# A change to a kernel

A Trainium2 kernel in raw Bass. Each change is traced through the code before it is run; then its result is given, and at the end why.

## The inputs

The reference program's inputs, by name, type and shape:

~~~text
L0_attn_x: float32 [16, 256, 128]
L0_attn_Wq: float32 [128, 128]
L0_attn_Wk: float32 [128, 128]
L0_attn_Wv: float32 [128, 128]
L0_attn_Wbeta: float32 [128, 4]
L0_attn_Wo: float32 [128, 128]
L0_attn_g_norm: float32 [32]
L0_ffn_W_r: float32 [128, 128]
L0_ffn_W_k: float32 [128, 128]
L0_ffn_W_v: float32 [128, 128]
L0_ffn_mu_r: float32 [128]
L0_ffn_mu_k: float32 [128]
L1_attn_Wq: float32 [8, 16, 128, 64]
L1_attn_bq: float32 [8, 16, 64]
L1_attn_Wk: float32 [8, 16, 128, 64]
L1_attn_bk: float32 [8, 16, 64]
L1_attn_Wv: float32 [8, 16, 128, 64]
L1_attn_bv: float32 [8, 16, 64]
L1_attn_Wo: float32 [8, 1024, 128]
L1_attn_bo: float32 [8, 128]
L1_attn_ln1_s: float32 [8, 128]
L1_attn_ln1_b: float32 [8, 128]
L1_attn_W1: float32 [8, 128, 512]
L1_attn_b1: float32 [8, 512]
L1_attn_W2: float32 [8, 512, 128]
L1_attn_b2: float32 [8, 128]
L1_attn_ln2_s: float32 [8, 128]
L1_attn_ln2_b: float32 [8, 128]
L1_ffn_weight: float32 [128, 128]
L1_ffn_ln_gamma: float32 [128]
L1_ffn_ln_beta: float32 [128]
L2_attn_Wq: float32 [128, 128]
L2_attn_bq: float32 [128]
L2_attn_Wk: float32 [128, 128]
L2_attn_bk: float32 [128]
L2_attn_Wv: float32 [128, 128]
L2_attn_bv: float32 [128]
L2_ffn_wi_w: float32 [512, 128]
L2_ffn_wo_w: float32 [128, 512]
L2_ffn_lora_As: float32 [8, 16, 128]
L2_ffn_lora_Bs: float32 [8, 512, 16]
L2_ffn_top_k_indices: int32 [2]
L2_ffn_top_k_values: float32 [2]
L3_attn_Wq: float32 [128, 128]
L3_attn_bq: float32 [128]
L3_attn_Wk: float32 [128, 128]
L3_attn_bk: float32 [128]
L3_attn_Wv: float32 [128, 128]
L3_attn_bv: float32 [128]
L3_attn_Wpos: float32 [128, 128]
L3_attn_Wout: float32 [128, 128]
L3_attn_bout: float32 [128]
L3_attn_u_bias: float32 [16, 8]
L3_attn_v_bias: float32 [16, 8]
L3_attn_ln_gamma: float32 [128]
L3_attn_ln_beta: float32 [128]
L3_ffn_w_gate: float32 [352, 128]
L3_ffn_w_up: float32 [352, 128]
L3_ffn_w_down: float32 [128, 352]
~~~

## The kernel

This version passes the check below. Parts that the changes do not touch are left out, as marked.

~~~python
import math
from contextlib import ExitStack
import concourse.bass as bass
import numpy as np
from concourse import mybir
F32 = mybir.dt.float32
I32 = mybir.dt.int32
ALU = mybir.AluOpType
ACT = mybir.ActivationFunctionType
AX = mybir.AxisListType
P = 128
B, T, D = 16, 256, 128
QT = 4
GT = QT * P
G = B * T // GT
NQ = GT // T
# ... lines 17 to 59 left out
class Ev:
    def __init__(self, ctx, nc, name, per=1, credit=0):
        self.sem, self.per, self.credit = ctx.enter_context(nc.semaphore(name)), per, credit
    def wait(self, eng, t, k=None):
        eng.wait_ge(self.sem, t * self.per + ((self.per if k is None else k) + self.credit))
    def wait_free(self, eng, t, k=None):
        eng.wait_ge(self.sem, t * self.per + (self.per if k is None else k))
    def grant(self, eng):
        eng.sem_inc(self.sem, self.credit)
def over_groups(eng, parts, gate=None, opening=None):
    most = max(lag for lag, _ in parts)
    first = most + most % 2
    def slot(s):
        if s == most and gate:
            gate()
        for lag, fn in parts:
            if 0 <= s - lag < G:
                fn(s - lag, (s - lag) % 2)
    if opening:
        opening()
    for s in range(first):
        slot(s)
    if most == first and gate:
        gate()
    with eng.Fori(0, (G - first) // 2) as j:
        if opening:
            opening()
        for v in range(2):
            for lag, fn in parts:
                fn(2 * j + (first + v - lag), (first + v - lag) % 2)
    for s in range(G, G + most):
        slot(s)
def over_layers(eng, layers, parts_of, hooks, opening=lambda: None):
    def slot(parts, s, low, high):
        for lag, fn in parts:
            if low <= s - lag < high:
                fn(s - lag, (s - lag) % 2)
    def one_layer(layer, low):
# ... lines 98 to 103 left out
        with eng.Fori(0, (G - 2) // 2) as j:
            opening()
            for v in range(2):
                for lag, fn in parts:
                    fn(2 * j + (2 + v - lag), (v - lag) % 2)
# ... lines 109 to 116 left out
def macaron(nc, A, out, stages=STAGES):
    ctx = ExitStack()
    with ctx:
# ... lines 120 to 143 left out
        bank = ctx.enter_context(nc.psum_tensor("bank", [P, 8, 512], F32))
# ... lines 145 to 166 left out
        x_written = ev("x_written", credit=2, by="vector")
# ... lines 168 to 174 left out
        def second_ln(n, eps, rep, apply_scale=None):
            def stats_dve(g, u):
# ... lines 177 to 193 left out
            def apply_dve(g, u):
# ... lines 195 to 206 left out
            return stats_dve, rstd_pool, apply_dve, transpose_pe
        def ln_steps(n, eps, src=None):
            def t(g):
                return g + n * G
            def stats_dve(g, u):
                if n:
                    x_written.wait(nc.vector, t(g) - G)
# ... lines 214 to 229 left out
            def apply_dve(g, u):
# ... lines 231 to 242 left out
            def copy_act(g, u):
# ... lines 244 to 247 left out
            return stats_dve, rstd_pool, apply_dve, transpose_pe, copy_act
        programs = {"tensor": [], "vector": [], "scalar": [], "gpsimd": [], "sync": []}
        def gate(eng, n):
            if n:
                return lambda: x_written.wait(eng, n * G - 1)
            return None
# ... lines 254 to 284 left out
        def ffn0(n, rep):
            stats_dve, rstd_pool, apply_dve, transpose_pe, copy_act = ln_steps(n, 1e-5)
# ... lines 287 to 316 left out
            def add_dve(g, u):
# ... lines 318 to 324 left out
                nc.vector.scalar_tensor_tensor(tiles(g), rv, 0.5, tiles(g), ALU.mult, ALU.add)\
                    .then_inc(x_written.sem, 1)
            programs["vector"].append(lambda e: over_groups(e, [(0, stats_dve), (1, apply_dve), (3, add_dve)]))
            programs["gpsimd"].append(lambda e: over_groups(e, [(0, rstd_pool)]))
            programs["tensor"].append(lambda e: over_groups(e, [(0, transpose_pe), (1, rk_pe), (2, v_pe)], gate(e, n)))
            programs["scalar"].append(lambda e: over_groups(e, [(0, copy_act), (1, act)], gate(e, n)))
# ... lines 331 to 383 left out
        def ffn1(n, rep):
            stats_dve, rstd_pool, apply_dve, _, _ = ln_steps(n, 1e-5)
# ... lines 386 to 421 left out
            def product_pe(g, u):
                s = g + rep * G
                f1_quant.wait(nc.tensor, s)
                x_written.wait_free(nc.tensor, g + n * G)
# ... lines 426 to 429 left out
            def add_dve(g, u):
                f1_psum.wait(nc.vector, g + rep * G)
                nc.vector.scalar_tensor_tensor(tiles(g), bank[:, 2 + u, :].rearrange("p (q d) -> p q d", q=QT),
                                               f1_s[:, 4:5], tiles(g), ALU.mult, ALU.add)\
                    .then_inc(x_written.sem, 1)
            programs["vector"] += [
                lambda e: over_groups(e, [(0, stats_dve), (1, apply_dve), (1, stats2_dve), (2, apply2_dve),
                                          (3, max_dve)]),
                scale_dve,
                lambda e: over_groups(e, [(0, quant_dve), (2, add_dve)])]
            programs["gpsimd"] += [lambda e: over_groups(e, [(0, rstd_pool), (1, rstd2_pool)]), scale_pool]
            programs["tensor"] += [lambda e: over_groups(e, [(0, transpose_pe)]),
                                   lambda e: over_groups(e, [(0, product_pe)], gate(e, n))]
            programs["scalar"].append(lambda e: over_groups(e, [(0, affine_act)], gate(e, n)))
# ... lines 444 to 498 left out
        def ffn2(n, rep):
            stats_dve, rstd_pool, apply_dve, transpose_pe, copy_act = ln_steps(n, 1e-5)
            def up_pe(g, u):
# ... lines 502 to 527 left out
            def down_pe(g, u):
                s = g + rep * G
                f2_sum.wait(nc.tensor, s)
                x_written.wait_free(nc.tensor, g + n * G)
# ... lines 532 to 537 left out
            def add_dve(g, u):
                f2_psum.wait(nc.vector, g + rep * G)
                nc.vector.scalar_tensor_tensor(tiles(g), bank[:, 6 + u, :].rearrange("p (q d) -> p q d", q=QT),
                                               0.5, tiles(g), ALU.mult, ALU.add).then_inc(x_written.sem, 1)
            programs["vector"].append(lambda e: over_groups(
                e, [(0, stats_dve), (1, apply_dve), (2, relu_dve), (3, add_dve)]))
            programs["gpsimd"].append(lambda e: over_groups(e, [(0, rstd_pool)]))
            programs["tensor"].append(lambda e: over_groups(
                e, [(0, transpose_pe), (1, up_pe), (2, down_pe)], gate(e, n)))
            programs["scalar"].append(lambda e: over_groups(e, [(0, copy_act), (1, relu_act)], gate(e, n)))
# ... lines 548 to 608 left out
                        dve.wait_ge(f3_wstep, k)
            prepare_first.append(ffn3_weights_dve)
        def ffn3(n, rep):
            stats_dve, rstd_pool, apply_dve, _, copy_act = ln_steps(n, 1e-5)
            def quant_x_dve(g, u):
                s = g + rep * G
                ln_applied.wait(nc.vector, g + n * G)
                nb = QT * D // BLOCK
                steps = fp4_steps(xn[:, u, :, :].rearrange("p q d -> p (q d)"),
                                  f3_xq[:, u, :, :].rearrange("p q d -> p (q d)"),
                                  f3_scale[:, 0:nb], f3_inv[:, 0:nb], f3_v[:, 0:QT * D], f3_m[:, 0:QT * D], nb)
                for i, step in enumerate(steps):
                    step().then_inc(f3_xstep.sem, 1)
                    f3_xstep.wait(nc.vector, s, i + 1)
            def transpose_pe(g, u):
                f3_xstep.wait(nc.tensor, g + rep * G)
                xt_ready.wait_free(nc.tensor, g + n * G)
                for q in range(QT):
                    last = nc.tensor.transpose(bank[:, u, q * P:(q + 1) * P], f3_xq[:, u, q, :], ident)
                last.then_inc(xt_psum.sem, 1)
# ... lines 629 to 634 stand in the diff
                    nc.tensor.matmul(bank[:, 3 + 2 * (q % 2), 0:FF3], xT_tile(u, q), wuT[:], start=True, stop=True)\
# ... lines 636 to 641 stand in the diff
                        .then_inc(f3_act.sem, 1)
            def quant_h_dve(g, u):
                s = g + rep * G
                for q in range(QT):
                    f3_act.wait(nc.vector, s, q + 1)
                    nc.vector.tensor_tensor(f3_h[:, q, :], f3_silu[:, q % 2, :], bank[:, 3 + 2 * (q % 2), 0:FF3],
                                            ALU.mult).then_inc(f3_mul.sem, 1)
                f3_mul.wait(nc.vector, s)
                f3_turned.wait_free(nc.vector, s)
                steps = fp4_steps(f3_h[:].rearrange("p q f -> p (q f)"),
                                  f3_hq[:, u, :, :].rearrange("p q f -> p (q f)"),
                                  f3_scale[:], f3_inv[:], f3_v[:], f3_m[:], NBH)
                for i, step in enumerate(steps):
                    step().then_inc(f3_hstep.sem, 1)
                    f3_hstep.wait(nc.vector, s, i + 1)
            def down_pe(g, u):
                s = g + rep * G
                t = g + n * G
                f3_hstep.wait(nc.tensor, s)
                for i, (r0, rows) in enumerate(F3B):
                    f3_copied.wait_free(nc.tensor, s, i + 1)
                    if i == 0:
                        x_written.wait(nc.tensor, t - 1)
# ... lines 665 to 667 left out
                    last.then_inc(f3_turned.sem, 1)
                f3_copied.wait(nc.tensor, s)
                for q in range(QT):
                    for i, (r0, rows) in enumerate(F3B):
                        last = nc.tensor.matmul(bank[:, 7, q * D:(q + 1) * D],
                                                f3_hT[0:rows, u, i, q * P:(q + 1) * P], wdT[0:rows, i, :],
                                                start=(i == 0), stop=(i == len(F3B) - 1))
                last.then_inc(f3_psum.sem, 1)
            def copy_h_act(g, u):
                s = g + rep * G
                f3_psum.wait_free(nc.scalar, s)
                for i, (r0, rows) in enumerate(F3B):
                    f3_turned.wait(nc.scalar, s, i + 1)
                    nc.scalar.activation(f3_hT[0:rows, u, i, :], bank[0:rows, 6 + i % 2, :], ACT.Copy)\
                        .then_inc(f3_copied.sem, 1)
            def add_dve(g, u):
                f3_psum.wait(nc.vector, g + rep * G)
                nc.vector.scalar_tensor_tensor(tiles(g), bank[:, 7, :].rearrange("p (q d) -> p q d", q=QT),
                                               0.5, tiles(g), ALU.mult, ALU.add).then_inc(x_written.sem, 1)
            programs["vector"].append(lambda e: over_groups(
# ... lines 688 to 696 stand in the diff
            wk2a = load("wk2a", [P, P], A["L2_attn_Wk"])
            wv2 = load("wv2", [P, P], A["L2_attn_Wv"])
            rows2 = sb("rows2", [1, 3, P])
            for i, b in enumerate("qkv"):
                loads.append((rows2[:, i, :], A[f"L2_attn_b{b}"].rearrange("(a d) -> a d", a=1)))
            a2_w = sb("a2_w", [P, 2, P])
            a2_wr = sb("a2_wr", [P, 2, P])
            a2_wv = sb("a2_wv", [P, P])
            a2_rowr = sb("a2_rowr", [1, 2, P])
            a2_b = sb("a2_b", [P, 2])
            turns += [(wq2[:], [(a2_w[:, 0, :], None)]), (wk2a[:], [(a2_w[:, 1, :], None)]),
                      (wv2[:], [(a2_wv[:], None)])]
            a2_qk = scratch("a2_qk", [P, 2, 2, GT])
            a2_v = scratch("a2_v", [P, 2, QT, D])
            a2_max = scratch("a2_max", [P, QT])
            a2_neg = scratch("a2_neg", [P, QT])
            a2_sum = scratch("a2_sum", [P, QT])
            a2_inv = scratch("a2_inv", [P, QT])
            a2_p = scratch("a2_p", [P, QT, T])
            a2_pT = scratch("a2_pT", [P, 2, TQ, T])
# ... lines 717 to 748 left out
        def attn2(n, rep):
            stats_dve, rstd_pool, apply_dve, transpose_pe, copy_act = ln_steps(n, 1e-5)
            SC = 0.125
            def proj_pe(g, u):
# ... lines 753 to 778 left out
            def attend_pe(g, u):
# ... lines 780 to 782 left out
                x_written.wait(nc.tensor, g + n * G - 1)
# ... lines 784 to 805 left out
            def softmax_dve(g, u):
# ... lines 807 to 826 left out
                last.then_inc(x_written.sem, 1)
# ... lines 828 to 837 left out
            programs["vector"].append(lambda e: over_groups(
                e, [(0, stats_dve), (1, apply_dve), (2, rope_dve), (3, softmax_dve)]))
            programs["gpsimd"].append(lambda e: over_groups(e, [(0, rstd_pool)]))
            programs["tensor"].append(lambda e: over_groups(
                e, [(0, transpose_pe), (1, proj_pe), (2, attend_pe)], gate(e, n)))
            programs["scalar"].append(lambda e: over_groups(
                e, [(0, copy_act), (1, v_act), (2, exp_act)], gate(e, n)))
        H0, DK0 = 4, 32
        J0 = NQ * LEVELS * TQ
        if "attn0" in used:
            scratch = stage_memory("attn0")
            w0 = sb("w0", [P, 3 * D + H0])
            for i, k in enumerate(("Wq", "Wk", "Wv")):
                loads.append((w0[:, i * D:(i + 1) * D], A[f"L0_attn_{k}"]))
            loads.append((w0[:, 3 * D:3 * D + H0], A["L0_attn_Wbeta"]))
            wo0 = load("wo0", [P, D], A["L0_attn_Wo"])
            g0 = sb("g0", [P, 1])
            for h in range(H0):
# ... lines 856 to 859 left out
            a0_beta = scratch("a0_beta", [P, 2, QT, H0])
            a0_rn = scratch("a0_rn", [P, 2, QT * 2 * H0])
# ... lines 862 to 865 left out
            a0_Z = scratch("a0_Z", [P, 2, H0, GT])
            a0_zeroed = sem("a0_zeroed")
            a0_A = scratch("a0_A", [P, TQ, H0, P])
            a0_QK = scratch("a0_QK", [P, TQ, H0, P])
            a0_I = scratch("a0_I", [P, TQ, H0, P])
            a0_It = scratch("a0_It", [P, TQ, H0, P])
            a0_X = scratch("a0_X", [P, TQ, H0, P])
# ... lines 873 to 879 left out
            a0_orn = scratch("a0_orn", [P, QT * H0])
# ... lines 881 to 888 left out
            a0_tcopied = ev("a0_tcopied", per=3)
# ... lines 890 to 914 left out
        def attn0(n, rep):
            stats_dve, rstd_pool, apply_dve, transpose_pe, copy_act = ln_steps(n, 1e-5)
# ... lines 917 to 919 left out
            def mask(c):
                return table[:, c:c + P].unsqueeze(1).to_broadcast([P, H0, P])
            def proj_pe(g, u):
                s = g + rep * G
                xt_ready.wait(nc.tensor, g + n * G)
                for q in range(QT):
                    a0_kept.wait_free(nc.tensor, s, q + 1)
                    nc.tensor.matmul(bank[:, 2 + q % 2, 0:3 * D + H0], xT_tile(u, q), w0[:], start=True, stop=True)\
                        .then_inc(a0_proj.sem, 1)
                a0_kept.wait(nc.tensor, s)
            def keep_act(g, u):
                s = g + rep * G
                a0_ready.wait_free(nc.scalar, s)
                for q in range(QT):
# ... lines 934 to 937 left out
                    nc.scalar.activation(a0_beta[:, u, q, :], b[:, 3 * D:3 * D + H0], ACT.Sigmoid)\
                        .then_inc(a0_kept.sem, 1)
            def squares_dve(g, u):
# ... lines 941 to 943 left out
                                        AX.X, ALU.add).then_inc(a0_ss.sem, 1)
            def unit_pool(g, u):
                s = g + rep * G
                a0_ss.wait(nc.gpsimd, s)
                nc.gpsimd.tensor_tensor(a0_rn[:, u, :], a0_rn[:, u, :], neghalf, ALU.pow).then_inc(a0_rnd.sem, 1)
            def unit_dve(g, u):
                s = g + rep * G
                a0_rnd.wait(nc.vector, s)
                for q in range(QT):
                    rn = a0_rn[:, u, q * 2 * H0:(q + 1) * 2 * H0].unsqueeze(2).to_broadcast([P, 2 * H0, DK0])
                    last = nc.vector.tensor_tensor(heads(a0_qk[:, u, q, :]), heads(a0_raw[:, u, q, 0:2 * D]), rn,
                                                   ALU.mult)
                last.then_inc(a0_unit.sem, 1)
                a0_unit.wait(nc.vector, s)
                for dst, src in ((a0_kb, a0_qk[:, u, :, D:2 * D]), (a0_vb, a0_raw[:, u, :, 2 * D:3 * D])):
                    for q in range(QT):
                        last = nc.vector.tensor_tensor(heads(dst[:, u, q, :]), heads(src[:, q, :]),
                                                       a0_beta[:, u, q, :].unsqueeze(2).to_broadcast([P, H0, DK0]),
                                                       ALU.mult)
                last.then_inc(a0_ready.sem, 1)
# ... lines 964 to 970 stand in the diff
                    last.then_inc(a0_turned.sem, 1)
            def turn_act(g, u):
                s = g + rep * G
                for i in range(3):
                    a0_turned.wait(nc.scalar, s, i + 1)
                    if i != 1:
# ... lines 977 to 986 stand in the diff
                        at = slice((b * TQ + c) * P, (b * TQ + c + 1) * P)
                        for i in range(2):
                            last = nc.tensor.matmul(bank[:, 3 - i + 3 * c, :].rearrange("p (h t) -> p h t", h=H0),
                                                    a0_T[:, 1, at], a0_Z[:, i, :, at], start=True, stop=True)
                        last.then_inc(a0_gram.sem, 1)
                    for k in range(LEVELS):
                        for c in range(TQ):
                            j = (b * LEVELS + k) * TQ + c
                            if k:
                                a0_next.wait(nc.tensor, s, j - TQ + 1)
                            else:
                                a0_masked.wait(nc.tensor, s, b * TQ + c + 1)
                            for h in range(H0):
                                last = nc.tensor.matmul(bank[:, 2 + 3 * c, h * P:(h + 1) * P], a0_A[:, c, h, :],
                                                        a0_I[:, c, h, :] if k else ident, start=True, stop=True)
                            last.then_inc(a0_ax.sem, 1)
                        for c in range(TQ):
                            j = (b * LEVELS + k) * TQ + c
                            a0_axm.wait(nc.tensor, s, j + 1)
                            for h in range(H0):
# ... lines 1007 to 1015 left out
                    for h in range(H0):
                        last = nc.tensor.matmul(bank[:, 2, h * DK0:(h + 1) * DK0], a0_It[:, 0, h, :],
                                                a0_vb[:, u, q0, st(h)], start=True, stop=True)
                    last.then_inc(a0_err_p.sem, 1)
                    a0_err_c.wait(nc.tensor, s, TQ * b + 1)
                    nc.tensor.matmul(bank[:, 3, 0:D], a0_qk[:, u, q0, D:2 * D], a0_err[:, 0, :],
                                     start=True, stop=True).then_inc(a0_S_p.sem, 1)
                    a0_S_c.wait(nc.tensor, s, b + 1)
                    nc.tensor.matmul(bank[:, 4, 0:D], a0_T[:, 2, q1 * P:(q1 + 1) * P], a0_S[:],
                                     start=True, stop=True).then_inc(a0_P_p.sem, 1)
                    a0_r_c.wait(nc.tensor, s, b + 1)
                    for h in range(H0):
                        last = nc.tensor.matmul(bank[:, 2, h * DK0:(h + 1) * DK0], a0_It[:, 1, h, :],
                                                a0_r[:, st(h)], start=True, stop=True)
                    last.then_inc(a0_err_p.sem, 1)
                    for h in range(H0):
                        nc.tensor.matmul(bank[:, 5, h * DK0:(h + 1) * DK0], a0_QK[:, 0, h, :], a0_err[:, 0, st(h)],
                                         start=True, stop=True)
                    a0_err_c.wait(nc.tensor, s, TQ * b + 2)
                    nc.tensor.matmul(bank[:, 5, D:2 * D], a0_T[:, 0, q1 * P:(q1 + 1) * P], a0_S[:],
                                     start=True, stop=False)
                    for h in range(H0):
# ... lines 1038 to 1043 stand in the diff
                last.then_inc(a0_oturned.sem, 1)
                a0_ocopied.wait(nc.tensor, s)
                for q in range(QT):
# ... lines 1047 to 1056 stand in the diff
                        nc.vector.tensor_tensor(a0_QK[:, c, :, :], four(bank[:, 3 + 3 * c, :]), mask(C_UPPER_EQ),
                                                ALU.mult).then_inc(a0_masked.sem, 1)
                    for k in range(LEVELS):
                        for c in range(TQ):
                            j = (b * LEVELS + k) * TQ + c
                            a0_ax.wait(nc.vector, s, j + 1)
                            nc.vector.tensor_tensor(a0_X[:, c, :, :], four(bank[:, 2 + 3 * c, :]),
                                                    mask(C_LEVEL + k * P), ALU.mult).then_inc(a0_axm.sem, 1)
                        for c in range(TQ):
                            j = (b * LEVELS + k) * TQ + c
                            a0_xax.wait(nc.vector, s, j + 1)
                            for i, (dst, on) in enumerate(((a0_I, k < LEVELS - 1), (a0_It, True))):
                                if on:
                                    old = dst[:, c, :, :] if k else mask(C_IDENT)
                                    last = nc.vector.tensor_tensor(dst[:, c, :, :], old,
                                                                   four(bank[:, 3 + i + 3 * c, :]), ALU.subtract)
                            last.then_inc(a0_next.sem, 1)
                    a0_err_p.wait(nc.vector, s, TQ * b + 1)
                    nc.vector.tensor_copy(a0_err[:, 0, :], bank[:, 2, 0:D]).then_inc(a0_err_c.sem, 1)
                    a0_S_p.wait(nc.vector, s, b + 1)
                    nc.vector.tensor_tensor(a0_S[:], bank[:, 3, 0:D], table[:, C_BLOCK:C_BLOCK + P], ALU.mult)\
                        .then_inc(a0_S_c.sem, 1)
                    a0_P_p.wait(nc.vector, s, b + 1)
                    nc.vector.tensor_tensor(a0_r[:], a0_vb[:, u, b * TQ + 1, :], bank[:, 4, 0:D], ALU.subtract)\
                        .then_inc(a0_r_c.sem, 1)
                    a0_err_p.wait(nc.vector, s, TQ * b + 2)
                    nc.vector.tensor_copy(a0_err[:, 1, :], bank[:, 2, 0:D]).then_inc(a0_err_c.sem, 1)
                    a0_o_p.wait(nc.vector, s, b + 1)
# ... lines 1085 to 1095 stand in the diff
                                        a0_orn[:].unsqueeze(2).to_broadcast([P, QT * H0, DK0]), ALU.mult)\
                    .then_inc(a0_onorm.sem, 1)
                a0_out.wait(nc.vector, s)
                nc.vector.tensor_tensor(tiles(g), bank[:, 6, :].rearrange("p (q d) -> p q d", q=QT), tiles(g),
                                        ALU.add).then_inc(x_written.sem, 1)
            def out_pool(g, u):
                s = g + rep * G
                a0_osq.wait(nc.gpsimd, s)
                apart(nc.gpsimd)
                nc.gpsimd.tensor_scalar(a0_orn[:], a0_orn[:], 1.0 / DK0, 1e-5, ALU.mult, ALU.add)\
                    .then_inc(a0_ornd.sem, 1)
                a0_ornd.wait(nc.gpsimd, s, 1)
                nc.gpsimd.tensor_tensor(a0_orn[:], a0_orn[:], neghalf[:, 0:QT * H0], ALU.pow)\
                    .then_inc(a0_ornd.sem, 1)
            def out_act(g, u):
                s = g + rep * G
                a0_oturned.wait(nc.scalar, s)
                nc.scalar.activation(a0_oT[:], bank[:, 7, :], ACT.Copy).then_inc(a0_ocopied.sem, 1)
            def program_pool(e):
                if n:
                    x_written.wait(e, n * G - 1)
                nc.gpsimd.memset(a0_Z[:], 0.0).then_inc(a0_zeroed, 1)
# ... lines 1118 to 1129 stand in the diff
        if "attn1" in used:
            scratch = stage_memory("attn1")
            w1p = {k: scratch(f"w1p{k}", [P, HK1]) for k in "kqv"}
            wo1 = scratch("wo1", [P, NB1, D])
            w1a = scratch("w1a", [P, F1])
            w1b = scratch("w1b", [P, NF1, D])
            rows_qk, rows_v1, rows_d = sb("rows_qk", [P, P]), sb("rows_v1", [96, P]), sb("rows_d", [48, P])
            cols_qk, cols_v1, cols_d = sb("cols_qk", [P, P]), sb("cols_v1", [P, 96]), sb("cols_d", [P, 48])
            block_rows = lambda a: a.rearrange("l (b hh) k -> (l b) (hh k)", hh=P // 64)
            loads.append((rows_qk[0:64, :], block_rows(A["L1_attn_bk"])))
            loads.append((rows_qk[64:128, :], block_rows(A["L1_attn_bq"])))
            loads.append((rows_v1[0:64, :], block_rows(A["L1_attn_bv"])))
            loads.append((rows_v1[64:96, :], A["L1_attn_b1"].rearrange("l (b f) -> (l b) f", f=P)))
            for i, k in enumerate(("bo", "ln1_s", "ln1_b", "b2", "ln2_s", "ln2_b")):
                loads.append((rows_d[i * NL1:(i + 1) * NL1, :], A[f"L1_attn_{k}"]))
            turns += [(rows_qk[:], [(cols_qk[:], None)]), (rows_v1[:], [(cols_v1[:], None)]),
                      (rows_d[:], [(cols_d[:], None)])]
            bqk = sb("bqk", [P, 2, NB1])
            bv1 = sb("bv1", [P, NB1])
            b11 = sb("b11", [P, NF1])
            bd1 = sb("bd1", [P, 6])
# ... lines 1151 to 1202 left out
        def attn1(n, rep):
            stats_dve, rstd_pool, apply_dve, transpose_pe, _ = ln_steps(n, 1e-5)
            seqs = lambda a: [a[..., b * T:(b + 1) * T] for b in range(NQ)]
            def zT_of(g):
                if isinstance(g, int):
# ... lines 1208 to 1213 left out
            def weights_sync(sp):
                def one_layer(layer):
                    one = lambda k: A[f"L1_attn_{k}"][bass.ds(layer, 1)]
                    first = isinstance(layer, int)
# ... lines 1218 to 1233 left out
                if n:
                    x_written.wait(sp, n * G - 1)
# ... lines 1236 to 1238 left out
            def steps(layer):
                def turn(g):
                    return layer * G + g
                def proj_pe(i):
                    def fn(g, u):
                        t = turn(g)
                        if i == 0:
                            a1_zt.wait_free(nc.tensor, t)
                        if i % 4 == 0 and isinstance(g, int):
                            nc.tensor.wait_ge((a1_half0, a1_half1)[i // 4], 48 * (layer + 1))
                        for j, k in enumerate("kqv"):
                            m = 3 * i + j
                            old = m - 5 if m >= 5 else m + NP1 - 4 if m < 4 else NP1 - 5
                            a1_read["kqv"[old % 3]].wait(nc.tensor, t if m >= 5 else t - 1, old // 3 + 1)
                            nc.tensor.matmul(bank[:, RING1[m % 5], :], w1p[k][:, i * P:(i + 1) * P], zT_of(g),
                                             start=True, stop=True).then_inc(a1_proj.sem, 1)
                    return fn
                def out_pe(i):
                    def fn(g, u):
                        t = turn(g)
                        a1_attd.wait(nc.tensor, t, i + 1)
                        if i == 0:
                            nc.tensor.wait_ge(a1_wo_loaded, 16 * (layer + 1))
                            a1_y_act.wait(nc.tensor, t - 1)
                            a1_h2_act.wait(nc.tensor, t - 2)
                        nc.tensor.matmul(bank[:, 6, :], wo1[:, i, :], a1_att[:, i % 4, :],
                                         start=(i == 0), stop=(i == NB1 - 1)).then_inc(a1_outd.sem, 1)
                    return fn
                def mlp_pe(g, u):
                    t = turn(g)
                    before = isinstance(g, int) and g < 0
# ... lines 1270 to 1277 left out
                    a1_y_act.wait(nc.tensor, t if isinstance(g, int) and g == G - 1 else t + 1)
# ... lines 1279 to 1283 left out
                def turn_in_pe(i):
                    def fn(g, u):
                        lns[i]["in"].wait(nc.tensor, turn(g))
                        for q in range(QT):
                            last = nc.tensor.transpose(bank[:, i, q * P:(q + 1) * P], a1_r[:, i, q * P:(q + 1) * P],
                                                       ident)
                        last.then_inc(lns[i]["turned"].sem, 1)
                    return fn
                def turn_back_pe(i):
                    def fn(g, u):
                        lns[i]["applied"].wait(nc.tensor, turn(g))
                        for q in range(QT):
                            last = nc.tensor.transpose(bank[:, i, q * P:(q + 1) * P], a1_xn[:, i, q, :], ident)
                        last.then_inc(lns[i]["back"].sem, 1)
                    return fn
                def exp_act(i):
                    def fn(g, u):
                        t = turn(g)
                        k, q = (bank[:, RING1[(3 * i + j) % 5], :] for j in range(2))
                        a1_proj.wait(nc.scalar, t, 3 * i + 1)
                        a1_read["v"].wait(nc.scalar, t, i - 1)
                        nc.scalar.activation(a1_ek[:, i % 2, :], k, ACT.Exp, bias=bqk[:, 0, i:i + 1])
                        nc.scalar.activation(a1_kf[:, i % 2, :], k, ACT.Relu, bias=bqk[:, 0, i:i + 1])\
                            .then_inc(a1_read["k"].sem, 1)
                        a1_proj.wait(nc.scalar, t, 3 * i + 2)
                        nc.scalar.activation(a1_eq[:, i % 2, :], q, ACT.Exp, bias=bqk[:, 1, i:i + 1])\
                            .then_inc(a1_qexp.sem, 1)
                    return fn
                def inv_act(i):
                    def fn(g, u):
                        t = turn(g)
                        a1_qfd.wait(nc.scalar, t, i + 1)
                        a1_attd.wait_free(nc.scalar, t, i + 1)
                        for q in range(NQ):
                            last = nc.scalar.activation(seqs(a1_z[:, i % 4, :])[q], seqs(a1_qf[:, i % 4, :])[q],
                                                        ACT.Ln, bias=table[:, C_TINY:C_TINY + 1],
                                                        scale=a1_ksum[:, i % 4, q:q + 1])
                        last.then_inc(a1_ln.sem, 1)
                        a1_ln.wait(nc.scalar, t, i + 1)
                        nc.scalar.activation(a1_z[:, i % 4, :], a1_z[:, i % 4, :], ACT.Exp, scale=-1.0)\
                            .then_inc(a1_inv.sem, 1)
                    return fn
# ... lines 1326 to 1347 left out
                def back_act(i):
                    def fn(g, u):
                        t = turn(g)
                        lns[i]["back"].wait(nc.scalar, t)
                        if i == 0:
                            lns[1]["in"].wait_free(nc.scalar, t)
                            nc.scalar.activation(a1_x1[:], bank[:, 0, :], ACT.Identity, bias=bd1[:, 2:3],
                                                 scale=bd1[:, 1:2]).then_inc(a1_x1d.sem, 1)
                        else:
                            apart(nc.scalar)
                            nc.scalar.activation(zT_of(g), bank[:, 1, :], ACT.Identity, bias=bd1[:, 5:6],
                                                 scale=bd1[:, 4:5]).then_inc(a1_zt.sem, 1)
                    return fn
                def feature_dve(i):
                    def fn(g, u):
                        t = turn(g)
                        b = [bank[:, RING1[(3 * i + j) % 5], :] for j in range(3)]
                        a1_read["k"].wait(nc.vector, t, i + 1)
                        for q in range(NQ):
                            last = nc.vector.scalar_tensor_tensor(
                                seqs(a1_kf[:, i % 2, :])[q], seqs(a1_ek[:, i % 2, :])[q], 1.0,
                                seqs(a1_kf[:, i % 2, :])[q], ALU.min, ALU.add,
                                accum_out=a1_ksum[:, i % 4, q:q + 1])
                        last.then_inc(a1_kfd.sem, 1)
                        a1_qexp.wait(nc.vector, t, i + 1)
                        nc.vector.tensor_scalar(a1_eq[:, i % 2, :], a1_eq[:, i % 2, :], 1.0, -1.0, ALU.min, ALU.add)\
                            .then_inc(a1_qmin.sem, 1)
                        a1_qmin.wait(nc.vector, t, i + 1)
                        nc.vector.scalar_tensor_tensor(a1_qf[:, i % 4, :], b[1], bqk[:, 1, i:i + 1],
                                                       a1_eq[:, i % 2, :], ALU.add, ALU.max)\
                            .then_inc(a1_read["q"].sem, 1)
                        a1_proj.wait(nc.vector, t, 3 * i + 3)
                        a1_kfd.wait(nc.vector, t, i + 1)
                        for q in range(NQ):
                            last = nc.vector.scalar_tensor_tensor(
                                seqs(a1_kv_terms[:])[q], seqs(b[2])[q], bv1[:, i:i + 1],
                                seqs(a1_kf[:, i % 2, :])[q], ALU.add, ALU.mult,
                                accum_out=a1_kv[:, i % 4, q:q + 1])
                        last.then_inc(a1_read["v"].sem, 1)
                    return fn
                def att_dve(i):
                    def fn(g, u):
                        t = turn(g)
                        a1_read["v"].wait(nc.vector, t, i + 1)
                        a1_inv.wait(nc.vector, t, i + 1)
                        a1_outd.wait_free(nc.vector, t, i + 1)
                        for q in range(NQ):
                            last = nc.vector.scalar_tensor_tensor(
                                seqs(a1_att[:, i % 4, :])[q], seqs(a1_qf[:, i % 4, :])[q], a1_kv[:, i % 4, q:q + 1],
                                seqs(a1_z[:, i % 4, :])[q], ALU.mult, ALU.mult)
                        last.then_inc(a1_attd.sem, 1)
                    return fn
                def norm_stats_dve(i):
                    def fn(g, u):
                        t, e = turn(g), lns[i]
                        e["turned"].wait(nc.vector, t)
                        for q in range(QT):
                            last = nc.vector.bn_stats(a1_st[:, i, q, :], bank[:, i, q * P:(q + 1) * P])
                        last.then_inc(e["stats"].sem, 1)
                        e["stats"].wait(nc.vector, t, 1)
                        apart(nc.vector)
                        for q in range(QT):
                            last = nc.vector.bn_aggr(a1_mv[:, i, q, :], a1_st[:, i, q, :])
                        last.then_inc(e["stats"].sem, 1)
                    return fn
                def norm_dve(i):
                    def fn(g, u):
                        t, e = turn(g), lns[i]
                        e["rstd"].wait(nc.vector, t)
                        for q in range(QT):
                            last = nc.vector.tensor_scalar(a1_xn[:, i, q, :], bank[:, i, q * P:(q + 1) * P],
                                                           a1_mv[:, i, q, 0:1], a1_rs[:, i, q:q + 1],
                                                           ALU.subtract, ALU.mult)
                        last.then_inc(e["applied"].sem, 1)
                    return fn
                def query_pool(i):
                    def fn(g, u):
                        t = turn(g)
                        a = a1_qf[:, i % 4, :]
                        a1_read["q"].wait(nc.gpsimd, t, i + 1)
                        apart(nc.gpsimd)
                        nc.gpsimd.tensor_scalar(a, a, 1.0, 1.0, ALU.add, ALU.mult).then_inc(a1_qfd.sem, 1)
                    return fn
                def residual_pool(i):
                    def fn(g, u):
                        t = turn(g)
                        if i == 0:
                            a1_y_act.wait(nc.gpsimd, t)
                            nc.gpsimd.tensor_tensor(a1_r[:, 0, :], a1_g[:], zT_of(g), ALU.add)\
                                .then_inc(lns[0]["in"].sem, 1)
                        else:
                            a1_h2_act.wait(nc.gpsimd, t)
                            nc.gpsimd.tensor_tensor(a1_r[:, 1, :], a1_g2[:], a1_x1[:], ALU.add)\
                                .then_inc(lns[1]["in"].sem, 1)
                    return fn
                def norm_rstd_pool(i):
                    def fn(g, u):
                        t, e = turn(g), lns[i]
                        e["stats"].wait(nc.gpsimd, t)
                        apart(nc.gpsimd)
                        nc.gpsimd.tensor_scalar(a1_rs[:, i, :], a1_mv[:, i, :, 1], 1e-6, 1.0, ALU.add, ALU.mult)\
                            .then_inc(e["rstd"].sem, 1)
                        e["rstd"].wait(nc.gpsimd, t, 1)
                        nc.gpsimd.tensor_tensor(a1_rs[:, i, :], a1_rs[:, i, :], neghalf[:, 0:QT], ALU.pow)\
                            .then_inc(e["rstd"].sem, 1)
                    return fn
                pe, act, dve, pool = [], [], [], []
                def of(parts, fn, i):
                    parts.append((0, fn(i)) if i >= 0 else (1, fn(i + NB1)))
                for w in range(NB1):
                    pe.append((0, proj_pe(w)))
                    of(pe, out_pe, w - 3)
# ... lines 1460 to 1483 left out
            def fin_pe(g, u):
                a1_f_copied.wait(nc.tensor, g)
                x_written.wait_free(nc.tensor, g + n * G)
# ... lines 1487 to 1490 left out
            def fin_dve(g, u):
                a1_f_turned.wait(nc.vector, g)
                nc.vector.tensor_tensor(tiles(g), bank[:, 2 + u, :].rearrange("p (q d) -> p q d", q=QT), tiles(g),
                                        ALU.add).then_inc(x_written.sem, 1)
            def program_pe(e):
                over_groups(e, [(0, transpose_pe)])
                xt_ready.wait(e, n * G + G - 1)
                if n:
                    x_written.wait(e, n * G - 1)
                over_layers(e, NL1, lambda layer: steps(layer)[0], NO_HOOKS)
                over_groups(e, [(0, fin_pe)])
            def program_act(e):
                if n:
                    x_written.wait(e, n * G - 1)
                over_groups(e, [(0, first_act)])
# ... lines 1506 to 1513 left out
            def program_dve(e):
                over_groups(e, [(0, stats_dve), (1, apply_dve)])
# ... lines 1516 to 1518 left out
                def bias_qkv(layer):
                    if not isinstance(layer, int):
# ... lines 1521 to 1526 left out
                def bias_y(layer):
                    if not isinstance(layer, int):
                        a1_x1d.wait(e, layer * G - 1)
                    nc.vector.tensor_copy(bd1[:, 0:3], per_d(0, layer)).then_inc(a1_bias_y, 1)
                def bias_mlp(layer):
                    if not isinstance(layer, int):
# ... lines 1533 to 1536 left out
                over_groups(e, [(0, fin_dve)])
            def program_pool(e):
                over_groups(e, [(0, rstd_pool)])
# ... lines 1540 to 1542 left out
                over_groups(e, [(0, fin_pool)])
# ... lines 1544 to 1643 left out
        def attn3(n, rep):
            stats_dve, rstd_pool, apply_dve, _, _ = ln_steps(n, 1e-5)
# ... lines 1646 to 1654 left out
            def proj_pe(g, u):
# ... lines 1656 to 1673 left out
                if isinstance(g, int) and g == 0:
# ... lines 1675 to 1723 left out
            def unit_pe(s, u, w):
# ... lines 1725 to 1747 left out
                if w >= 3:
# ... lines 1749 to 1753 left out
                    if v == 0:
                        x_written.wait(nc.tensor, s - rep * G + n * G - 1)
# ... lines 1756 to 1797 left out
            def finish_dve(g, u):
                a3_out.wait(nc.vector, g + rep * G)
                nc.vector.tensor_tensor(tiles(g), bank[:, 3, :].rearrange("p (q d) -> p q d", q=QT), tiles(g),
                                        ALU.add).then_inc(x_written.sem, 1)
# ... lines 1802 to 1830 left out
            def pos_pool(pool):
                if n:
                    x_written.wait(pool, n * G - 1)
# ... lines 1834 to 1836 left out
                over_groups(pool, [(0, rstd_pool), (1, rstd2_pool), (3, main_pool)])
# ... lines 1838 to 1843 left out
            def program_dve(e):
                over_groups(e, [(0, stats_dve), (1, apply_dve), (1, stats2_dve), (2, apply2_dve),
                                (3, swap_dve), (3, proj_dve), (4, finish_dve), (3, main_dve)])
            def swap_dve(g, u):
                if isinstance(g, int) and g == 0:
# ... lines 1849 to 1853 left out
            def program_act(e):
                e.wait_ge(a3_cleared, rep + 1)
                over_groups(e, [(0, affine_act), (1, proj_act), (2, tail_act), (1, main_act)])
# ... lines 1857 to 1859 left out
            programs["tensor"].append(lambda e: over_groups(
                e, [(0, transpose_pe), (1, proj_pe), (2, tail_pe), (1, main_pe)], gate(e, n)))
# ... lines 1862 to 1877 left out
        with nc.Block() as block:
            @block.sync
            def _(sp):
# ... lines 1881 to 1886 left out
                x_written.wait(sp, len(stages) * G - 1)
# ... lines 1888 to 1966 left out
~~~

## The check

Each version is built for the chip and then run in the instruction-level simulator with its race detector on. The run must end, and the outputs must be finite and agree with the reference within bounds. A version can fail by a data race, a semaphore race, a deadlock, NaN or inf, wrong values, a read of memory that it has not written, or a refusal by the build. The simulator fills memory that was never written with NaN and refuses most reads of bytes that still belong to an earlier tile.

## Change 1, to the kernel above

~~~diff
--- before.py
+++ after.py
@@ -629,6 +629,8 @@
             def up_pe(g, u):
                 s = g + rep * G
                 xt_ready.wait(nc.tensor, g + n * G)
+                if n and isinstance(g, int) and g == 0:
+                    x_written.wait(nc.tensor, n * G - 1)
                 for q in range(QT):
                     f3_mul.wait_free(nc.tensor, s, q + 1)
                     nc.tensor.matmul(bank[:, 2 + 2 * (q % 2), 0:FF3], xT_tile(u, q), wgT[:], start=True, stop=True)
@@ -636,6 +638,8 @@
                         .then_inc(f3_up.sem, 1)
             def silu_act(g, u):
                 s = g + rep * G
+                if n and isinstance(g, int) and g == 0:
+                    x_written.wait(nc.scalar, n * G - 1)
                 for q in range(QT):
                     f3_up.wait(nc.scalar, s, q + 1)
                     nc.scalar.activation(f3_silu[:, q % 2, :], bank[:, 2 + 2 * (q % 2), 0:FF3], ACT.Silu)\
@@ -688,9 +692,9 @@
                 e, [(0, stats_dve), (1, apply_dve), (1, quant_x_dve), (2, quant_h_dve), (3, add_dve)]))
             programs["gpsimd"].append(lambda e: over_groups(e, [(0, rstd_pool)]))
             programs["tensor"].append(lambda e: over_groups(
-                e, [(0, transpose_pe), (1, up_pe), (2, down_pe)], gate(e, n)))
+                e, [(0, transpose_pe), (1, down_pe), (0, up_pe)], gate(e, n)))
             programs["scalar"].append(lambda e: over_groups(
-                e, [(0, copy_act), (1, silu_act), (2, copy_h_act)], gate(e, n)))
+                e, [(0, copy_act), (1, copy_h_act), (0, silu_act)], gate(e, n)))
         if "attn2" in used:
             scratch = stage_memory("attn2")
             wq2 = load("wq2", [P, P], A["L2_attn_Wq"])
@@ -964,7 +968,7 @@
             def turn_pe(g, u):
                 s = g + rep * G
                 a0_ready.wait(nc.tensor, s)
-                x_written.wait_free(nc.tensor, g + n * G)
+                x_written.wait(nc.tensor, g + n * G - 1)
                 for i, src in enumerate((a0_qk[:, u, :, 0:D], a0_qk[:, u, :, D:2 * D], a0_kb[:, u, :, :])):
                     for q in range(QT):
                         last = nc.tensor.transpose(bank[:, 4 + i, q * P:(q + 1) * P], src[:, q, :], ident)
@@ -977,10 +981,10 @@
                         for h in range(H0):
                             nc.scalar.activation(a0_Z[st(h), i // 2, h, :], bank[st(h), 4 + i, :], ACT.Copy)
                     nc.scalar.activation(a0_T[:, i, :], bank[:, 4 + i, :], ACT.Copy).then_inc(a0_tcopied.sem, 1)
-            def solve_pe(g, u):
-                s = g + rep * G
-                a0_tcopied.wait(nc.tensor, s)
-                for b in range(NQ):
+            def solve_pe(b):
+                def fn(g, u):
+                    s = g + rep * G
+                    a0_tcopied.wait(nc.tensor, s)
                     if b:
                         a0_o_c.wait(nc.tensor, s, b)
                     for c in range(TQ):
@@ -1038,6 +1042,9 @@
                         last = nc.tensor.matmul(bank[:, 5, D + h * DK0:D + (h + 1) * DK0], a0_QK[:, 1, h, :],
                                                 a0_err[:, 1, st(h)], start=False, stop=(h == H0 - 1))
                     last.then_inc(a0_o_p.sem, 1)
+                return fn
+            def out_pe(g, u):
+                s = g + rep * G
                 a0_onorm.wait(nc.tensor, s)
                 for q in range(QT):
                     last = nc.tensor.transpose(bank[:, 7, q * P:(q + 1) * P], a0_on[:, q, :], ident)
@@ -1047,10 +1054,10 @@
                     last = nc.tensor.matmul(bank[:, 6, q * D:(q + 1) * D], a0_oT[:, q * P:(q + 1) * P], wog[:],
                                             start=True, stop=True)
                 last.then_inc(a0_out.sem, 1)
-            def solve_dve(g, u):
-                s = g + rep * G
-                four = lambda a: a.rearrange("p (h t) -> p h t", h=H0)
-                for b in range(NQ):
+            def solve_dve(b):
+                def fn(g, u):
+                    s = g + rep * G
+                    four = lambda a: a.rearrange("p (h t) -> p h t", h=H0)
                     for c in range(TQ):
                         a0_gram.wait(nc.vector, s, b * TQ + c + 1)
                         nc.vector.tensor_tensor(a0_A[:, c, :, :], four(bank[:, 2 + 3 * c, :]), mask(C_UPPER), ALU.mult)
@@ -1085,11 +1092,16 @@
                     nc.vector.tensor_copy(a0_o[:, b * TQ:(b + 1) * TQ, :],
                                           bank[:, 5, 0:TQ * D].rearrange("p (q d) -> p q d", q=TQ))\
                         .then_inc(a0_o_c.sem, 1)
+                return fn
+            def square_out_dve(g, u):
+                s = g + rep * G
                 a0_o_c.wait(nc.vector, s)
                 nc.vector.tensor_tensor(a0_os[:], a0_o[:], a0_o[:], ALU.mult).then_inc(a0_osq.sem, 1)
                 a0_osq.wait(nc.vector, s, 1)
                 nc.vector.tensor_reduce(a0_orn[:], a0_os[:].rearrange("p q (h k) -> p (q h) k", k=DK0), AX.X, ALU.add)\
                     .then_inc(a0_osq.sem, 1)
+            def finish_dve(g, u):
+                s = g + rep * G
                 a0_ornd.wait(nc.vector, s)
                 nc.vector.tensor_tensor(a0_on[:].rearrange("p q (h k) -> p (q h) k", k=DK0),
                                         a0_o[:].rearrange("p q (h k) -> p (q h) k", k=DK0),
@@ -1118,12 +1130,14 @@
                 over_groups(e, [(0, rstd_pool), (2, unit_pool), (3, out_pool)])
             def program_act(e):
                 e.wait_ge(a0_zeroed, 1)
-                over_groups(e, [(0, copy_act), (1, keep_act), (2, turn_act), (2, out_act)])
+                over_groups(e, [(2, turn_act), (0, copy_act), (1, keep_act), (2, out_act)])
             programs["vector"].append(lambda e: over_groups(
-                e, [(0, stats_dve), (1, apply_dve), (2, squares_dve), (3, solve_dve), (2, unit_dve)]))
+                e, [(0, stats_dve), (1, apply_dve), (3, solve_dve(0)), (2, squares_dve), (3, solve_dve(1)),
+                    (3, square_out_dve), (2, unit_dve), (3, finish_dve)]))
             programs["gpsimd"].append(program_pool)
             programs["tensor"].append(lambda e: over_groups(
-                e, [(0, transpose_pe), (1, proj_pe), (2, turn_pe), (2, solve_pe)], gate(e, n)))
+                e, [(2, turn_pe), (2, solve_pe(0)), (0, transpose_pe), (1, proj_pe), (2, solve_pe(1)),
+                    (2, out_pe)], gate(e, n)))
             programs["scalar"].append(program_act)
         NL1, HK1, F1 = 8, 1024, 512
         NB1, NF1 = HK1 // P, F1 // P
~~~

### Trace

1. Hunks, in order.
 - `up_pe` (ffn3): for Python-int `g == 0` and `n`, an extra wait on `x_written`. It precedes writes to banks 2 to 5.
 - `silu_act`: the same wait on the scalar queue, ahead of writes to `f3_silu`.
 - ffn3 tensor list becomes transpose lag 0, down lag 1, up lag 0. The scalar list becomes copy 0, copy_h 1, silu 0.
 - `turn_pe` (attn0): `wait_free(t)` becomes `wait(t-1)`, guarding banks 4, 5, 6.
 - `solve_pe` and `solve_dve` become factories over `b`. Their tails split into `out_pe` (banks 7, 6, `a0_oT`), `square_out_dve` (`a0_o`, `a0_os`, `a0_orn`) and `finish_dve` (`a0_on`, bank 6, tiles).
 - The attn0 scalar, vector and tensor lists are reordered.

2. Constants. G = 16*256/512 = 8, and NQ = 512/256 = 2. `Ev.wait(t)` on `x_written` is a value of t+1+2 and `wait_free(t)` is t+1. With the credit of 2 these mean t+1 real adds and t-1 real adds.

3. ffn3 slots. `most` = 1 and `first` = 2. Slot 0 holds transpose(0), up(0). The gate opens slot 1, which holds transpose(1), down(0), up(1). The Fori has 3 trips, covering slots 2 to 7. Slot 8 holds down(7) alone. The index for lag 0 is 2j+2+v and for lag 1 it is 2j+1+v, with parity (2+v-lag)%2, which is right.

4. Does up(0), before the gate, touch banks the earlier stage still uses? The new wait is `n*G - 1`, value n*G+2, so n*G real adds: every add of earlier stages. Earlier scalar reads precede `copy_act(0)` on the scalar queue, and `xt_ready.wait` follows that. `silu_act(0)` has its own wait before `f3_silu`. The lag-0 index is a Python int only in the opening slots, so g == 0 is caught once. Covered.

5. Can ffn3 deadlock? PE slot g: transpose(g), down(g-1), up(g). ACT slot g: copy(g), copy_h(g-1), silu(g). DVE slot g+2: stats(g+2), apply(g+1), quant_x(g+1), quant_h(g), add(g-1).
 - up(g) at later q waits for `f3_mul` from quant_h(g), behind quant_x(g+1). By the printed lines that needs only `ln_applied` and statistics, not up(g).
 - down(g-1) waits for quant_h(g-1) in DVE slot g+1, which needs silu(g-1) and up(g-1), both in slot g-1 of their queues.
 - down(g-1) also waits `x_written(t-1)`, that is add(g-2), the last part of DVE slot g+1. It needs down(g-2), issued one PE slot earlier.
 - copy_h(g-1) sits behind copy(g), which needs transpose(g), the first part of PE slot g.
 First trip: up(0) waits on quant_h(0) in DVE slot 2, behind apply(1) and quant_x(1), neither needing transpose(1) by the printed lines. Middle, g = 4: down(3) needs quant_h(3) in DVE slot 5, behind apply(4) and quant_x(4). Last: down(7) needs quant_h(7) in DVE slot 9. No cycle appears. The wait inside the general `apply_dve` is left out.

6. ffn3 buffers. `xT` parity u is rewritten by copy(g). silu(g-2), which waited for all of up(g-2), is ahead on the scalar queue, now by a whole slot more. Banks 2 to 5 are guarded by `f3_mul.wait_free`; the product reads both the silu result and the odd bank, so its completion frees the pair. Banks 6 and 7 keep the relative order of down, copy_h and add. `f3_hT` keeps `f3_psum.wait_free`. Nothing is lost.

7. attn0 slots. PE `most` = `first` = 2, so slots 0 and 1 still run transpose(0), then transpose(1), proj(0), and the gate follows. Slot g+2 on PE: turn(g), solve0(g), transpose(g+2), proj(g+1), solve1(g), out(g). ACT: turn(g), copy(g+2), keep(g+1), out(g). DVE slot g+3: stats(g+3), apply(g+2), solve0(g), squares(g+1), solve1(g), square_out(g), unit(g+1), finish(g). Pool slot g+3: rstd(g+3), unit(g+1), out(g).

8. Is there a cycle? PE solve0(g) needs DVE solve0(g), behind apply(g+2), which comes before transpose(g+2) in the data flow. DVE squares(g+1) needs keep(g+1), so proj(g+1), which PE issues before solve1(g). keep(g+1) sits behind copy(g+2), whose transpose(g+2) precedes proj(g+1). DVE solve1(g) meets PE solve1(g). square_out(g) feeds pool out(g), behind pool unit(g+1), which needs squares(g+1), already earlier on DVE. unit(g+1) precedes finish(g), which feeds `a0_onorm` to out(g) and then waits `a0_out`. turn(g+1) needs unit(g+1) and finish(g), both reachable. Numbers: slot 2 on PE (g = 0) pairs with DVE slot 3. PE slot 5 (g = 3) pairs with DVE slot 6: turn(3) needs finish(2) in DVE slot 5. PE slot 9 (turn 7, solve0, solve1, out) pairs with DVE slot 10. No cycle.

9. Do proj(g+1)'s writes to banks 2 and 3 meet DVE reads of solve0(g)? On PE, `a0_S_c.wait` covers the read of bank 3, and `a0_err_c.wait(nc.tensor, s, TQ*b + 2)` covers the last copy out of bank 2, both before `a0_o_p`. DVE may then still read bank 5, which proj does not write. proj ends with `a0_kept.wait(nc.tensor, s)`, so ACT has left banks 2 and 3 before solve1 writes there; `a0_o_c.wait(nc.tensor, s, b)` frees bank 5.

10. Bank 6: finish(g) reads it after out(g). The old order put unit(g+1) after that read, so `a0_ready` covered it. Now unit comes first, leaving `a0_ready` insufficient. The new wait in turn(g+1) has t = g+1+nG, value t+2, so t real adds, the last being finish(g). For g = 0, n = 0 the value is 2, met by the granted credit. Bank 7 is read by `out_act`, and `a0_ocopied.wait` holds PE.

11. Single buffers. `a0_T` and `a0_Z` are rewritten by turn_act(g+1) after turn_pe(g+1), behind solve1(g) in PE order; the Trainium skill's TensorE page states that matmuls complete in program order. `a0_orn` is untouched by unit(g+1), which reads `a0_rn` of its parity. `a0_on` is rewritten after `a0_out` of the previous group. `a0_QK`, `a0_err` and `a0_S` are rewritten only after a later PE increment. `a0_qk` and `a0_vb` written by unit(g+1) are of the other parity from solve(g). The second `a0_tcopied.wait` in solve1 repeats a value already met.

12. Names after the split. `out_pe`, `square_out_dve` and `finish_dve` each define `s`. `four` is used only inside the solve function, and `b` is bound by the factory. The omitted lines keep their indentation depth. The wait `a0_o_c.wait(nc.vector, s)` heads `square_out_dve`, before `a0_o` is read.

13. Weighing. No fault was found. The riskiest new access is turn_pe(g+1) into bank 6 while finish(g) may still read it, closed by `x_written.wait(nc.tensor, g + n * G - 1)`. Next is proj between the two solve halves, closed by the `a0_err_c` and `a0_kept` waits. Residual doubt lies in omitted lines: credits of `a0_ready` and waits in `apply_dve`. The forecast is a pass.

Verdict before the run: it passes the check (chance of passing: 87 in 100).

### Result

The version passed the check.

## Why change 1 passed

A near version failed with a data race:

~~~text
PsumBankConflict: PSUM bank conflict (core 0): DVE READ(bank) and the earlier PE WRITE(bank) both use PSUM bank 6, partitions 0-31, and nothing orders them: the earlier instruction is PE instruction #615 and engine DVE is only synchronized with PE instructions through #603.
Prior Instruction I-1037 :  PE Matmult out=[dt.float32@bank_set+3456:[[4096, 128], [1, 128]]] in=[dt.float32@const_table_set:[[2594, 128], [1, 128]], dt.float32@arena_set+8160:[[25728, 128], [1, 128]]] start_tensor_calc=True stop_tensor_calc=True is_transpose=True tile_size=(128, 128) tile_position=(0, 0)  update:S[a0_turned]++1
[cut]
~~~

From that version to this one:

~~~diff
--- before.py
+++ after.py
@@ -969,5 +969,5 @@
                 s = g + rep * G
                 a0_ready.wait(nc.tensor, s)
-                x_written.wait_free(nc.tensor, g + n * G)
+                x_written.wait(nc.tensor, g + n * G - 1)
                 for i, src in enumerate((a0_qk[:, u, :, 0:D], a0_qk[:, u, :, D:2 * D], a0_kb[:, u, :, :])):
                     for q in range(QT):
~~~

The easiest place to break was PSUM bank 6. `out_pe(g)` fills it, `finish_dve(g)` reads it in its last instruction, and `turn_pe(g+1)` overwrites it through `bank[:, 4 + i, ...]` at i = 2. Before the change, `unit_dve(g+1)` followed the whole of `solve_dve(g)`, so `a0_ready` also proved the read done. Now `(2, unit_dve)` stands before `(3, finish_dve)`, and `a0_ready` proves nothing about it.

`x_written.wait(nc.tensor, g + n * G - 1)` closes this. By `Ev` (per 1, credit 2), with t the absolute index of the group being turned, it asks for t+2, which is t real adds, the previous group's finish included. The near version's `wait_free` asks for t+1, which is t-1 adds, one short.

Its message shows that gap. A PE transpose into bank 6 that increments `a0_turned` is unordered with a DVE read of bank 6. PE #615 minus #603 is 12, the number of transposes in `turn_pe` (3 × QT), so #603 is likely the last output matmul. The message does not name the DVE instruction; it is likely the add in `finish_dve`. That rule comes from the code and the message. The PSUM page adds that a TensorE write and a VectorE read of one bank and quadrant at once collide.

The trace in hindsight. The forecast was right. Step 10 decided it: it saw that moving `unit_dve` ahead of the bank 6 read leaves `a0_ready` insufficient, and counted t+2 as t real adds. Step 13 named the same access as the riskiest. The near version's message confirms the hazard of step 10. The pass settles, for the simulator, the cycle searches of steps 5 and 8 and the left-out wait inside `apply_dve`. Step 6 leaned on the credit of `f3_mul`, whose declaration is left out, and step 13 names the unseen credit of `a0_ready`. The chip itself was not run.

To carry over. When a stage is split and a producer's signal moves ahead of the stage's last PSUM read, check which wait used to prove that read done, and count the replacement wait with its credit to see that it covers the last group that used the same bank: the immediately preceding group where, as with bank 6 here, every group uses one bank.
